# Second weight-staging phase: staging slots reopened over the mixer's buffers, part of one FFN slab split on ACT and DVE, and per-tile waits before the last matmul

A Trainium2 kernel in raw Bass, reviewed for correctness before it was run.

## The reference

~~~python
import numpy as np
import jax
import jax.numpy as jnp
def _softmax(x, axis=-1):
    return jax.nn.softmax(x, axis=axis)
def _gelu(x):
    return jax.nn.gelu(x, approximate=True)
def _silu(x):
    return jax.nn.silu(x)
def _sigmoid(x):
    return jax.nn.sigmoid(x)
def _layernorm(x, axis=-1, eps=1e-05):
    m = jnp.mean(x, axis=axis, keepdims=True)
    v = jnp.var(x, axis=axis, keepdims=True)
    return (x - m) / jnp.sqrt(v + eps)
def _scatter_add(tgt, idx, src, axis=0):
    return tgt.at[idx].add(src)
def _segment_sum(src, seg, n):
    return jax.ops.segment_sum(src, seg, n)
kernel_name = 'mk_gps_d1_gnn_r8_85a073'
def setup_inputs(seed: int=0):
    np.random.seed(seed)
    _w = jnp.asarray
    def _rec_inputs():
        import jax
        import jax.numpy as jnp
        _gk = jax.random.key(seed)
        x = -6.415e-05 + 1 * jax.random.normal(jax.random.fold_in(_gk, 1), (1250, 1024), jnp.float32)
        _s = jax.random.randint(jax.random.fold_in(_gk, 2), (20000,), 0, 1250, jnp.int32)
        _d = jax.random.randint(jax.random.fold_in(_gk, 3), (20000,), 0, 1250, jnp.int32)
        _loop = jnp.arange(1250, dtype=jnp.int32)
        src = jnp.concatenate([_s, _d, _loop])
        dst = jnp.concatenate([_d, _s, _loop])
        _o = jnp.argsort(dst, stable=True)
        src = src[_o]
        dst = dst[_o]
        return (x, src, dst)
    x, src, dst = _rec_inputs()
    def _L0_gnn_setup():
        import jax, jax.numpy as jnp
        import numpy as np
        N_NODES = 1250
        N_EDGES = 20000
        DIM = 1024
        key = jax.random.key(seed)
        k1, k2, k3 = jax.random.split(key, 3)
        x = jax.random.normal(k1, (N_NODES, DIM), dtype=jnp.float32)
        edge_index = jax.random.randint(k2, (2, N_EDGES), 0, N_NODES, dtype=jnp.int64)
        W = jax.random.normal(k3, (DIM, DIM), dtype=jnp.float32) * (1.0 / np.sqrt(DIM))
        b = jnp.zeros((DIM,), dtype=jnp.float32)
        return {'x': x, 'edge_index': edge_index, 'W': W, 'b': b}
    _L0_gnn_all = _L0_gnn_setup()
    _L0_gnn_in = {k: v for k, v in _L0_gnn_all.items() if k in ('W', 'b')}
    del _L0_gnn_all
    def _L0_mix_setup():
        import jax, jax.numpy as jnp
        import numpy as np
        NUM_HEADS = 16
        EPS = 1e-06
        def elu_plus_one(x):
            return jax.nn.elu(x) + 1.0
        key = jax.random.key(seed)
        ks = jax.random.split(key, 9)
        B, L, E = (4, 512, 1024)
        s = 1.0 / np.sqrt(E)
        return {'query': jax.random.normal(ks[0], (B, L, E), jnp.float32), 'Wq': jax.random.normal(ks[1], (E, E), jnp.float32) * s, 'bq': jax.random.normal(ks[2], (E,), jnp.float32) * 0.01, 'Wk': jax.random.normal(ks[3], (E, E), jnp.float32) * s, 'bk': jax.random.normal(ks[4], (E,), jnp.float32) * 0.01, 'Wv': jax.random.normal(ks[5], (E, E), jnp.float32) * s, 'bv': jax.random.normal(ks[6], (E,), jnp.float32) * 0.01, 'Wo': jax.random.normal(ks[7], (E, E), jnp.float32) * s, 'bo': jax.random.normal(ks[8], (E,), jnp.float32) * 0.01}
    _L0_mix_all = _L0_mix_setup()
    _L0_mix_in = {k: v for k, v in _L0_mix_all.items() if k in ('Wq', 'bq', 'Wk', 'bk', 'Wv', 'bv', 'Wo', 'bo')}
    del _L0_mix_all
    def _L0_ffn_setup():
        import jax, jax.numpy as jnp
        import numpy as np
        D_IN, D_HID = (1024, 512)
        def _ternary(key, shape):
            return jax.random.randint(key, shape, -1, 2).astype(jnp.float32)
        def _tlin(x, w, s):
            return jnp.einsum('bsi,oi->bso', x, w) * s
        key = jax.random.key(seed)
        ks = jax.random.split(key, 12)
        inv = lambda fan: 1.0 / np.sqrt(fan).astype(np.float32)
        return {'x': jax.random.normal(ks[0], (4, 256, D_IN), dtype=jnp.float32), 'w1_w': _ternary(ks[1], (D_HID, D_IN)), 'w1_s': jax.random.uniform(ks[2], (D_HID,), dtype=jnp.float32) * inv(D_IN), 'w2_w': _ternary(ks[3], (D_HID, D_IN)), 'w2_s': jax.random.uniform(ks[4], (D_HID,), dtype=jnp.float32) * inv(D_IN), 'h1_w': _ternary(ks[5], (D_HID, D_HID)), 'h1_s': jax.random.uniform(ks[6], (D_HID,), dtype=jnp.float32) * inv(D_HID), 'h2_w': _ternary(ks[7], (D_HID, D_HID)), 'h2_s': jax.random.uniform(ks[8], (D_HID,), dtype=jnp.float32) * inv(D_HID), 'w3_w': _ternary(ks[9], (D_IN, D_HID)), 'w3_s': jax.random.uniform(ks[10], (D_IN,), dtype=jnp.float32) * inv(D_HID)}
    _L0_ffn_all = _L0_ffn_setup()
    _L0_ffn_in = {k: v for k, v in _L0_ffn_all.items() if k in ('w1_w', 'w1_s', 'w2_w', 'w2_s', 'h1_w', 'h1_s', 'h2_w', 'h2_s', 'w3_w', 'w3_s')}
    del _L0_ffn_all
    return {'x': x, 'src': src, 'dst': dst, 'L0_gnn_W': _L0_gnn_in['W'], 'L0_gnn_b': _L0_gnn_in['b'], 'L0_mix_Wq': _L0_mix_in['Wq'], 'L0_mix_bq': _L0_mix_in['bq'], 'L0_mix_Wk': _L0_mix_in['Wk'], 'L0_mix_bk': _L0_mix_in['bk'], 'L0_mix_Wv': _L0_mix_in['Wv'], 'L0_mix_bv': _L0_mix_in['bv'], 'L0_mix_Wo': _L0_mix_in['Wo'], 'L0_mix_bo': _L0_mix_in['bo'], 'L0_ffn_w1_w': _L0_ffn_in['w1_w'], 'L0_ffn_w1_s': _L0_ffn_in['w1_s'], 'L0_ffn_w2_w': _L0_ffn_in['w2_w'], 'L0_ffn_w2_s': _L0_ffn_in['w2_s'], 'L0_ffn_h1_w': _L0_ffn_in['h1_w'], 'L0_ffn_h1_s': _L0_ffn_in['h1_s'], 'L0_ffn_h2_w': _L0_ffn_in['h2_w'], 'L0_ffn_h2_s': _L0_ffn_in['h2_s'], 'L0_ffn_w3_w': _L0_ffn_in['w3_w'], 'L0_ffn_w3_s': _L0_ffn_in['w3_s']}
def reference(x, src, dst, L0_gnn_W, L0_gnn_b, L0_mix_Wq, L0_mix_bq, L0_mix_Wk, L0_mix_bk, L0_mix_Wv, L0_mix_bv, L0_mix_Wo, L0_mix_bo, L0_ffn_w1_w, L0_ffn_w1_s, L0_ffn_w2_w, L0_ffn_w2_s, L0_ffn_h1_w, L0_ffn_h1_s, L0_ffn_h2_w, L0_ffn_h2_s, L0_ffn_w3_w, L0_ffn_w3_s):
    import jax
    import jax.numpy as jnp
    def _L0_gnn_ref(x, edge_index, W, b):
        import jax, jax.numpy as jnp
        import numpy as np
        N_NODES = 1250
        N_EDGES = 20000
        DIM = 1024
        n = x.shape[0]
        loops = jnp.arange(n, dtype=edge_index.dtype)
        src = jnp.concatenate([edge_index[0], loops])
        dst = jnp.concatenate([edge_index[1], loops])
        deg = jax.ops.segment_sum(jnp.ones_like(dst, dtype=x.dtype), dst, num_segments=n)
        dinv = jnp.where(deg > 0, jax.lax.rsqrt(deg), jnp.zeros_like(deg))
        norm = dinv[src] * dinv[dst]
        h = x @ W
        msg = h[src] * norm[:, None]
        out = jax.ops.segment_sum(msg, dst, num_segments=n) + b
        return jax.nn.relu(out)
    def _L0_mix_ref(query, Wq, bq, Wk, bk, Wv, bv, Wo, bo):
        import jax, jax.numpy as jnp
        import numpy as np
        NUM_HEADS = 16
        EPS = 1e-06
        def elu_plus_one(x):
            return jax.nn.elu(x) + 1.0
        B, L, E = query.shape
        H = NUM_HEADS
        d = E // H
        def proj(x, W, b):
            return jnp.einsum('ble,fe->blf', x, W) + b
        def heads(x):
            return x.reshape(B, L, H, d).transpose(0, 2, 1, 3)
        Q = heads(proj(query, Wq, bq))
        K = heads(proj(query, Wk, bk))
        V = heads(proj(query, Wv, bv))
        phiQ = elu_plus_one(Q)
        phiK = elu_plus_one(K)
        S = jnp.einsum('bhki,bhkj->bhij', phiK, V)
        Z = phiK.sum(axis=-2)
        num = jnp.einsum('bhqi,bhij->bhqj', phiQ, S)
        denom = jnp.einsum('bhqi,bhi->bhq', phiQ, Z)[..., None] + EPS
        context = (num / denom).transpose(0, 2, 1, 3).reshape(B, L, E)
        return jnp.einsum('ble,fe->blf', context, Wo) + bo
    def _L0_ffn_ref(x, w1_w, w1_s, w2_w, w2_s, h1_w, h1_s, h2_w, h2_s, w3_w, w3_s):
        import jax, jax.numpy as jnp
        import numpy as np
        D_IN, D_HID = (1024, 512)
        def _ternary(key, shape):
            return jax.random.randint(key, shape, -1, 2).astype(jnp.float32)
        def _tlin(x, w, s):
            return jnp.einsum('bsi,oi->bso', x, w) * s
        h = jax.nn.silu(_tlin(x, w1_w, w1_s)) * _tlin(x, w2_w, w2_s)
        h = jax.nn.gelu(_tlin(h, h1_w, h1_s), approximate=False)
        h = jax.nn.gelu(_tlin(h, h2_w, h2_s), approximate=False)
        return _tlin(h, w3_w, w3_s)
    edge_index = jnp.stack([src, dst])
    xn = _layernorm(x, axis=-1)
    x = x + _L0_gnn_ref(xn, edge_index, L0_gnn_W, L0_gnn_b) + _L0_mix_ref(xn[None], L0_mix_Wq, L0_mix_bq, L0_mix_Wk, L0_mix_bk, L0_mix_Wv, L0_mix_bv, L0_mix_Wo, L0_mix_bo)[0]
    x = x + _L0_ffn_ref(_layernorm(x, axis=-1)[None], L0_ffn_w1_w, L0_ffn_w1_s, L0_ffn_w2_w, L0_ffn_w2_s, L0_ffn_h1_w, L0_ffn_h1_s, L0_ffn_h2_w, L0_ffn_h2_s, L0_ffn_w3_w, L0_ffn_w3_s)[0]
    return x
_drawn_inputs = setup_inputs
def setup_inputs(seed=0):
    import zlib
    import numpy as np
    out = dict(_drawn_inputs(seed))
    spreads = {'L0_gnn_b': (0.0, 0.1)}
    factors = {}
    for name, (base, spread) in spreads.items():
        noise = np.random.default_rng([zlib.crc32(name.encode()), seed]).standard_normal(out[name].shape)
        drawn = base * np.exp(spread * noise) if base else spread * noise
        out[name] = jnp.asarray(drawn.astype(out[name].dtype))
    for name, factor in factors.items():
        out[name] = (out[name] * factor).astype(out[name].dtype)
    return out
~~~

## The kernel before

This version passed the check below.

Parts that the change does not touch are left out, as marked.

~~~python
from contextlib import ExitStack
import concourse.bass as bass
from concourse import mybir
F32 = mybir.dt.float32
F32R = mybir.dt.float32r
BF16 = mybir.dt.bfloat16
F16 = mybir.dt.float16
I32 = mybir.dt.int32
U16 = mybir.dt.uint16
I16 = mybir.dt.int16
ALU = mybir.AluOpType
ACT = mybir.ActivationFunctionType
AX = mybir.AxisListType
RMAX = bass.bass_isa.ReduceOp.max
P = 128
N = 1250
D = 1024
HID = 512
E = 41250
NT = -(-N // P)
KD = D // P
KH = HID // P
HALF = 512
NCH = -(-E // P)
ROWS_P, ROWS_T = 108, 3
NCH_PAD = 336
STATIC_CHUNKS = 6
EXTRA_CHUNKS = 2
EX_COL = 64
PAIRS = STATIC_CHUNKS // 2
OH_BUFS = 3
KEY_BUFS = 4
WIN = 16
WCOLS = WIN * NT
NWIN = NT * P // WIN
WPT = P // WIN
CHUNKS = [(0, 418), (418, 416), (834, 416)]
RING = 10
PHI_BUFS = 3
STAGE_A = 10
STAGE_B = 4
HI_ACT = 64
LO_POOL = 10
LO_DVE = 40
WO_BUFS = 4
PH_BUFS = 3
XR_BUFS = 3
EXACT_COUNT = 4096
LN_EPS = 1e-5
DEN_EPS = 1e-6
NEVER = 2000
BIG = 400.0
KV0, Q0, G0, M0, A0, B0, C0, D0, E0 = 0, 32, 48, 64, 72, 80, 88, 92, 96
NSLICE = 104
GATED = [(2 * s + f, c) for s in range(2) for c in range(3) for f in range(2)]
def rows(t):
    return min(P, N - t * P)
def units():
    u = [("kv", s, t) for s in range(4) for t in range(NT)]
    u += [("q", 0, 0), ("z", 0), ("z", 1)]
    u += [("q", f, c) for f in range(KD) for c in range(3) if f or c]
    u += [("h", 0, t) for t in range(NT)]
    u += [("agg", 0, t) for t in range(NT)]
    u += [("h", 1, t) for t in range(NT)]
    u += [("m", 0, p) for p in range(KD)]
    u += [("agg", 1, t) for t in range(NT)]
    u += [("mix", 0, t) for t in range(2)]
    u += [("m", 1, p) for p in range(KD)]
    u += [("mix", 0, t) for t in range(2, NT)]
    u += [("mix", 1, t) for t in range(NT)]
    for f, c in GATED:
        u += [("a", f, c), ("b", f, c)]
    u += [("g1", f, c) for c in range(3) for f in range(KH)]
    u += [("g2", f, c) for c in range(3) for f in range(KH)]
    u += [("y", t, h) for t in range(NT) for h in range(2)]
    return {name: i for i, name in enumerate(u)}
UNIT = units()
NBANK = 3
SLAB_END = {KV0 + KD * s + KD - 1: UNIT["kv", s, NT - 1] for s in range(4)}
SLAB_END.update({Q0 + KD - 1: UNIT["q", 3, 2], Q0 + 2 * KD - 1: UNIT["q", 7, 2]})
SLAB_END.update({G0 + KD * (h + 1) - 1: UNIT["h", h, NT - 1] for h in range(2)})
SLAB_END.update({M0 + KD - 1: UNIT["mix", 0, NT - 1], A0 + KD - 1: UNIT["b", 1, 2], B0 + KD - 1: UNIT["b", 3, 2],
                 C0 + KH - 1: UNIT["g1", KH - 1, 2], D0 + KH - 1: UNIT["g2", KH - 1, 2]})
def windows_of(step):
    if 10 <= step < 37:
        return list(range(3 * (step - 10), min(3 * (step - 9), NWIN)))
    return []
def sums_of(step):
    return step + 1 + (step + 1) // NT
def tile_ended(step):
    return [w // WPT for w in windows_of(step) if w % WPT == WPT - 1]
def build(nc, x, src_cols, dst_cols, dst_rows, wslices, wo, bkv, bq, gb, bo, scales, w3s, out):
    with ExitStack() as ctx:
        def sb(name, shape, dt, where=ctx):
            return where.enter_context(nc.sbuf_tensor(name, shape, dt))
        def sem(name):
            return ctx.enter_context(nc.semaphore(name))
        PS = ctx.enter_context(nc.psum_tensor("PS", [P, 8, 512], F32))
        act_t = sb("act_t", [P, 2, KD, N], F32R)
        ring = sb("ring", [P, RING, 2, 512], F32R)
        stage = sb("stage", [P, STAGE_B, 512], F32)
        ident = sb("ident", [P, P], F32)
        ones = sb("ones", [P, P], F32)
# ... lines 104 to 106 left out
        bq_sb = sb("bq_sb", [P, KD], F32)
        scl = sb("scl", [P, 4, KH], F32)
        cmx = sb("cmx", [P, 16], F32)
        stats = sb("stats", [P, 2, 12], F32)
# ... lines 111 to 116 left out
        with ExitStack() as r1:
            stage_x = sb("stage_x", [P, STAGE_A - STAGE_B, 512], F32, r1)
        wo_sb = sb("wo_sb", [P, WO_BUFS, 512], F32)
        ph_in = sb("ph_in", [P, PH_BUFS, 418], F32)
# ... lines 121 to 180 left out
        phin_d = nc.dram_tensor("phin_d", [KD, P, N], F32, kind="Internal").ap()
        ct_d = nc.dram_tensor("ct_d", [NT, P, NT * P], U16, kind="Internal").ap()
        x1_d = nc.dram_tensor("x1_d", [N, D], F32, kind="Internal").ap()
        x2_d = nc.dram_tensor("x2_d", [N, D], F32, kind="Internal").ap()
        acc_full = sem("acc_full")
        acc_free = [sem(f"acc_free{b}") for b in range(NBANK)]
        stage_in = [sem(f"stage_in{i}") for i in range(STAGE_A)]
        w_hi = sem("w_hi")
        w_ready = sem("w_ready")
# ... lines 190 to 251 left out
        ph_hi = sem("ph_hi")
        ph_lo = sem("ph_lo")
        xr_in = [sem(f"xr_in{i}") for i in range(2 * NT)]
        x2_stored = [sem(f"x2_stored{i}") for i in range(2)]
# ... lines 256 to 259 left out
        g_hi = sem("g_hi")
        g_lo = sem("g_lo")
        y_in = [sem(f"y_in{i}") for i in range(XR_BUFS)]
        y_ready = sem("y_ready")
        y_stored = [sem(f"y_stored{i}") for i in range(XR_BUFS)]
        dve_chain = sem("dve_chain")
        pool_chain = sem("pool_chain")
        def bank(i):
            return i % NBANK
        def wait_read(eng, i):
            eng.wait_ge(acc_free[bank(i)], i // NBANK + 1)
        def wait_full(eng, i):
            eng.wait_ge(acc_full, i + 1)
        def slice_ready(k):
            return k + 1 if k < M0 else k + 1 - KD
        def wait_released(eng, k):
            if k in SLAB_END:
                wait_full(eng, SLAB_END[k])
            else:
                eng.wait_ge(w_used, k + 1 - sum(e < k for e in SLAB_END))
        def slot(k):
            return k % RING
        slices = list(range(M0)) + list(range(A0, NSLICE))
        def stage_slot(n):
            return n % STAGE_A if n < HI_ACT else n % STAGE_B
        stage_uses = [[n for n in range(len(slices)) if stage_slot(n) == i] for i in range(STAGE_A)]
        def stage_buf(n):
            i = stage_slot(n)
            return stage[:, i, :] if i < STAGE_B else stage_x[:, i - STAGE_B, :]
        def loads_freed_by(n):
            uses = stage_uses[stage_slot(n)]
            i = uses.index(n) + 1
            return uses[i:i + 1]
        def weight_hi(eng, copy, n):
            k = slices[n]
            i = stage_slot(n)
            eng.wait_ge(stage_in[i], 16 * (stage_uses[i].index(n) + 1))
            if k >= RING:
                wait_released(eng, k - RING)
            copy(ring[:, slot(k), 0, :], stage_buf(n)).then_inc(w_hi, 1)
        def weight_lo(eng, n):
            k = slices[n]
            eng.wait_ge(w_hi, n + 1)
            if n:
                eng.wait_ge(w_ready, n)
            eng.tensor_tensor(ring[:, slot(k), 1, :], stage_buf(n),
                              ring[:, slot(k), 0, :].bitcast(F32), ALU.subtract).then_inc(w_ready, 1)
        def xrows(d, t):
            return d[t * P:t * P + rows(t), :]
        block = ctx.enter_context(nc.Block())
        @block.sync
        def _(sp):
            sp.dma_start(xrow[:, 0, :], xrows(x, 0)).then_inc(x_in[0], 16)
            sp.dma_start(xrow[:, 1, :], xrows(x, 1)).then_inc(x_in[1], 16)
            sp.dma_start(e_src[:], src_cols).then_inc(edges_in, 16)
            sp.dma_start(e_dst[:], dst_cols).then_inc(edges_in, 16)
            sp.dma_start(d_rows[0:ROWS_P], dst_rows).then_inc(edges_in, 16)
# ... lines 317 to 341 left out
            for step in range(64):
                if step in (NT + 1, 2 * NT + 1):
                    kvb_load(step // NT + 1)
                for dt in (tile_ended(step - 1) if step >= 1 else []):
                    sp.wait_ge(ct_ready, dt + 1)
                    sp.dma_start(ct_d[dt], ctile[:, dt % 2].rearrange("p a b -> p (a b)")).then_inc(ct_stored[dt % 2], 16)
                    if dt + KEY_BUFS < NT:
                        keys_load(dt + KEY_BUFS)
                if step >= 40 and (step - 40) % 3 == 2 and (step - 40) // 3 >= 1:
                    phin_store((step - 40) // 3 - 1)
            phin_store(KD - 1)
            for b in range(PHI_BUFS):
                sp.wait_ge(phin_stored[b], 16 * len(range(b, KD, PHI_BUFS)))
            for b in range(2):
                sp.wait_ge(ct_stored[b], 16 * NT // 2)
# ... lines 357 to 377 left out
            def ph_load(i):
                if i >= PH_BUFS:
                    sp.wait_ge(ph_lo, i - PH_BUFS + 1)
                f, c = divmod(i, 3)
                o, n = CHUNKS[c]
                sp.dma_start(ph_in[:, i % PH_BUFS, 0:n], phin_d[f, :, o:o + n]).then_inc(ph_loaded[i % PH_BUFS], 16)
            ctu_load(0)
# ... lines 385 to 387 left out
            xh_load(1)
            sp.wait_ge(w_ready, HI_ACT)
            for p in range(WO_BUFS):
                wo_load(p)
# ... lines 392 to 412 left out
            def xr_load(i):
                half, t = divmod(i, NT)
                b = i % XR_BUFS
                if i >= XR_BUFS:
                    j = i - XR_BUFS
                    if j < NT:
                        sp.wait_ge(x2h_stored[j % 2], 16 * (j // 2 + 1))
                    else:
                        sp.wait_ge(x2_stored[j % 2], 16 * ((j - NT) // 2 + 1))
                        sp.wait_ge(xn_ready, NT + j - NT + 1)
                if half == 0:
                    sp.dma_start(xr[0:rows(t), b, 0:512], x1_d[t * P:t * P + rows(t), 0:512]).then_inc(xr_in[i], 16)
                else:
                    sp.wait_ge(x2h_stored[t % 2], 16 * (t // 2 + 1))
                    sp.dma_start(xr[0:rows(t), b, 0:512], x2_d[t * P:t * P + rows(t), 0:512]).then_inc(xr_in[i], 16)
# ... lines 428 to 430 left out
            for i in range(2 * NT):
# ... lines 432 to 437 left out
                sp.dma_start(x2_d[t * P:t * P + rows(t), cols], xr[0:rows(t), i % XR_BUFS, cols]).then_inc(
                    (x2_stored if half else x2h_stored)[i % 2], 16)
                if i + XR_BUFS < 2 * NT:
                    xr_load(i + XR_BUFS)
# ... lines 442 to 448 left out
            for t in range(XR_BUFS):
                y_load(t)
            for t in range(NT):
                sp.wait_ge(y_ready, 2 * t + 2)
                sp.dma_start(xrows(out, t), xr[0:rows(t), t % XR_BUFS, :]).then_inc(y_stored[t % XR_BUFS], 16)
                if t + XR_BUFS < NT:
                    y_load(t + XR_BUFS)
            for b in range(XR_BUFS):
                sp.wait_ge(y_stored[b], 16 * len(range(b, NT, XR_BUFS)))
        @block.gpsimd
        def _(pool):
            chain = [0]
            def link(ins):
                chain[0] += 1
                ins.then_inc(pool_chain, 1)
                pool.wait_ge(pool_chain, chain[0])
            def load(n):
                pool.dma_start(stage_buf(n), wslices[n]).then_inc(stage_in[stage_slot(n)], 16)
            for n in range(STAGE_A):
                load(n)
            link(nc.gpsimd.memset(ident[:], 0.0))
            nc.gpsimd.affine_select(out=ident[:], in_=ident[:], compare_op=ALU.not_equal, fill=1.0, base=0,
                                    pattern=[[-1, P]], channel_multiplier=1).then_inc(consts, 1)
            def weights(n):
                if n >= HI_ACT:
                    weight_hi(pool, nc.gpsimd.tensor_copy, n)
                if n < LO_POOL or n >= LO_DVE:
                    weight_lo(nc.gpsimd, n)
                for m in loads_freed_by(n):
                    pool.wait_ge(w_ready, n + 1)
                    load(m)
            for n in range(8):
                weights(n)
            link(nc.gpsimd.memset(eps_sb, DEN_EPS))
            nc.gpsimd.memset(ones[:], 1.0).then_inc(consts, 1)
            nc.gpsimd.memset(st_blk[:], 0.0).then_inc(consts, 1)
            nc.gpsimd.iota(iota_i[:], [[1, WCOLS]], base=0, channel_multiplier=0).then_inc(consts, 1)
            nc.gpsimd.iota(d_id[:, 0, :], [[1, ROWS_T]], base=1, channel_multiplier=ROWS_T,
                           allow_small_or_imprecise_dtypes=True).then_inc(consts, 1)
            nc.gpsimd.iota(d_id[:, 1, :], [[-1, ROWS_T]], base=int(BIG), channel_multiplier=-ROWS_T,
                           allow_small_or_imprecise_dtypes=True).then_inc(consts, 1)
            nc.gpsimd.iota(thr[:], [[WIN, NWIN]], base=0, channel_multiplier=0,
                           allow_small_or_imprecise_dtypes=True).then_inc(consts, 1)
            pool.wait_ge(score_ready, 1)
            nc.gpsimd.partition_all_reduce(sall[:], smax[:], P, RMAX).then_inc(bounds_max, 1)
            for n in range(8, 42):
                weights(n)
            pool.wait_ge(cmx_ready, 1)
            nc.gpsimd.partition_all_reduce(cmx[:, 12:13], cmx[:, 11:12], P, RMAX).then_inc(cmx_all, 1)
            for n in range(42, len(slices)):
                weights(n)
        @block.scalar
        def _(act):
            def ln_root(i):
                act.wait_ge(var_ready, i + 1)
                nc.scalar.activation(ln[0:rows(i % NT), i % 2, 1:2], ln[0:rows(i % NT), i % 2, 0:1],
                                     ACT.Sqrt).then_inc(std_ready, 1)
            def ln_apply(i):
                t = i % NT
                r = rows(t)
                act.wait_ge(rstd_ready, i + 1)
                if i >= 2:
                    act.wait_ge(tr_done, 2 * (i - 1))
                if i < NT:
                    to, of = xn[0:r, i % 2, :], xrow[0:r, i % 2, :]
                else:
                    to, of = xn2[0:r, i % 2, :], xr[0:r, i % XR_BUFS, :]
                nc.scalar.activation(to, of, ACT.Identity, bias=ln[0:r, i % 2, 5:6],
                                     scale=ln[0:r, i % 2, 4:5]).then_inc(xn_ready, 1)
            def transposed_hi(i):
                t = i % NT
                for g in range(2):
                    act.wait_ge(tr_done, 2 * i + g + 1)
                    nc.scalar.activation(
# ... lines 523 to 525 left out
            def adj_out(w):
                dt, j = divmod(w, WPT)
                act.wait_ge(adj_done, w + 1)
                if j == 0 and dt >= 2:
                    act.wait_ge(ct_stored[dt % 2], 16 * (dt // 2))
                    act.wait_ge(csum_ready, dt - 1)
                nc.scalar.activation(
                    ctile[:, dt % 2, :, j * WIN:(j + 1) * WIN],
                    PS[:, 5 + w % 2, 0:WCOLS].rearrange("p (a b) -> p b a", a=WIN),
                    ACT.Copy).then_inc(cnt_ready, 1)
            def hi(n):
                weight_hi(act, lambda o, i: nc.scalar.activation(o, i, ACT.Copy), n)
            ln_root(0)
            hi(0)
            hi(1)
            ln_apply(0)
            hi(2)
            hi(3)
            transposed_hi(0)
            ln_root(1)
            hi(4)
            hi(5)
            ln_apply(1)
            for n in range(6, 10):
                hi(n)
            for step in range(40):
                r = rows(step % NT)
# ... lines 553 to 557 left out
                if step % NT == NT - 1:
                    for n in range(step // NT * KD + 10, step // NT * KD + 16):
                        hi(n)
                counted = windows_of(step - 1) if step else []
                for w in counted[:1]:
                    adj_out(w)
# ... lines 564 to 572 left out
                if step % NT == NT - 1:
                    for n in range(step // NT * KD + 16, step // NT * KD + 18):
                        hi(n)
            act.wait_ge(deg_copied, 1)
            nc.scalar.activation(deg[:, 1, :], deg[:, 0, :], ACT.Sqrt).then_inc(root_deg, 1)
# ... lines 578 to 592 left out
            def den_copy(i):
                n = CHUNKS[i % 3][1]
                act.wait_ge(den_done, i + 1)
                if i >= 2:
# ... lines 597 to 600 left out
            for i in range(24):
                f, c = divmod(i, 3)
                n = CHUNKS[c][1]
                u = UNIT["q", f, c]
                if i % 12 == 11:
                    for k in range(42 + 8 * (i // 12), 48 + 8 * (i // 12)):
                        hi(k)
                act.wait_ge(qmin_ready, i + 1)
                nc.scalar.activation(qmin[:, i % 2, 0:n], qmin[:, i % 2, 0:n], ACT.Exp).then_inc(qact_ready, 1)
# ... lines 610 to 617 left out
                if i % 12 == 11:
                    for k in range(48 + 8 * (i // 12), 50 + 8 * (i // 12)):
                        hi(k)
            def h_out(half, t):
                u = UNIT["h", half, t]
# ... lines 623 to 635 left out
            for t in range(NT):
                if t == NT - 1:
                    for n in range(58, HI_ACT):
                        hi(n)
                h_out(0, t)
                if t < 2:
# ... lines 642 to 650 left out
            def m_out(half, p):
                u = UNIT["m", half, p]
                wait_full(act, u)
                to = m1[:, 0, p, :] if half else ring[:, slot(M0 + p), 0, :]
                nc.scalar.activation(to, PS[:, bank(u), :], ACT.Copy).then_inc(m_hi, 1)
            wait_full(act, UNIT["h", 1, NT - 1])
            for p in range(KD):
                m_out(0, p)
            def ph_split(i):
                f, c = divmod(i, 3)
                o, n = CHUNKS[c]
                act.wait_ge(ph_loaded[i % PH_BUFS], 16 * (i // PH_BUFS + 1))
                nc.scalar.activation(act_t[:, 0, f, o:o + n], ph_in[:, i % PH_BUFS, 0:n], ACT.Copy).then_inc(ph_hi, 1)
            for t in range(NT):
                for i in range(3 * t, min(3 * t + 3, 3 * KD)):
                    ph_split(i)
                if t + 2 < NT:
                    cf_out(NT + t + 2)
            wait_full(act, UNIT["agg", 1, NT - 1])
            for p in range(KD):
                m_out(1, p)
            for t in range(NT):
                ln_root(NT + t)
                if t >= 1:
                    transposed_hi(NT + t - 1)
                ln_apply(NT + t)
            for i, (f, c) in enumerate(GATED):
                o, n = CHUNKS[c]
                u = UNIT["a", f, c]
                wait_full(act, u)
                if i >= 2:
                    wait_read(act, UNIT["b", *GATED[i - 2]])
                nc.scalar.activation(sil[:, i % 2, 0:n], PS[:, bank(u), 0:n], ACT.Silu,
                                     scale=scl[:, 0, f:f + 1]).then_inc(acc_free[bank(u)], 1)
                if i == 0:
                    transposed_hi(2 * NT - 1)
                wait_read(act, UNIT["b", f, c])
                nc.scalar.activation(hid_t[:, 0, f, o:o + n], hb[:, i % 2, 0:n], ACT.Copy).then_inc(hid_hi, 1)
            for g in range(2):
                for i in range(12):
                    c, f = divmod(i, KH)
                    o, n = CHUNKS[c]
                    u = UNIT[("g1", "g2")[g], f, c]
                    j = 12 * g + i
                    wait_full(act, u)
                    if j == 0:
                        act.wait_ge(hid_lo, 12)
                    if j >= 2:
                        act.wait_ge(g_lo, j - 1)
                    nc.scalar.activation(hb[:, i % 2, 0:n], PS[:, bank(u), 0:n], ACT.Gelu,
                                         scale=scl[:, 2 + g, f:f + 1]).then_inc(acc_free[bank(u)], 1)
                    wait_read(act, u)
                    to = hid_t if g else act_t
                    nc.scalar.activation(to[:, 0, f, o:o + n], hb[:, i % 2, 0:n], ACT.Copy).then_inc(g_hi, 1)
        @block.vector
        def _(dve):
            chain = [0]
            def link(ins):
                chain[0] += 1
                ins.then_inc(dve_chain, 1)
                dve.wait_ge(dve_chain, chain[0])
            def ln_stats(i):
                t = i % NT
                r = rows(t)
                src = xrow[0:r, i % 2, :] if i < NT else xr[0:r, i % XR_BUFS, :]
                for g in range(2):
                    link(dve.bn_stats(stats[0:r, i % 2, 6 * g:6 * g + 6], src[:, 512 * g:512 * g + 512]))
# ... lines 718 to 720 left out
            def newton(v, root, y, tmp, tmp2, last):
# ... lines 722 to 724 left out
                link(dve.tensor_scalar(tmp, tmp2, -0.5, 1.5, ALU.mult, ALU.add))
                return dve.tensor_tensor(last, y, tmp, ALU.mult)
            def ln_finish(i):
                r = rows(i % NT)
# ... lines 729 to 744 left out
            def edge_list():
# ... lines 746 to 763 left out
                for t in range(ROWS_T):
                    lo, hi = score[a, 0, :, t], score[a, 1, :, t]
                    link(dve.tensor_scalar(lo, thr[a], d_rng[a, 0, t:t + 1], None, ALU.is_ge))
                    link(dve.scalar_tensor_tensor(lo, thr[a], d_rng[a, 1, t:t + 1], lo, ALU.is_le, ALU.mult))
                    link(dve.tensor_scalar(hi, lo, d_id[a, 0, t:t + 1], None, ALU.mult))
                    link(dve.tensor_scalar(lo, lo, d_id[a, 1, t:t + 1], None, ALU.mult))
                dve.tensor_reduce(smax[a].rearrange("p (a b) -> p a b", a=2), score[a], AX.X, ALU.max).then_inc(score_ready, 1)
# ... lines 771 to 779 left out
            def first_chunk(w):
                return dve.value_load(bounds[0:1, w:w + 1], min_val=0, max_val=NCH)
            def end_chunk(w):
                return dve.value_load(bounds[0:1, NWIN + w:NWIN + w + 1], min_val=0, max_val=NCH + 1)
            trips = dve.alloc_register("extra_trips")
            dve.reg_mov(trips, 0)
# ... lines 786 to 925 left out
            def den_invert(i):
                n = CHUNKS[i % 3][1]
                dve.wait_ge(den_read, i + 1)
                dve.reciprocal(rec[:, i % 2, 0:n], rec[:, i % 2, 0:n]).then_inc(rec_ready, 1)
            def den_apply(i):
                f, c = divmod(i, 3)
                o, n = CHUNKS[c]
                dve.wait_ge(rec_ready, i + 1)
                dve.wait_ge(phiq_ready, i + 1)
# ... lines 935 to 980 left out
            def m_lo(half, p):
                u = UNIT["m", half, p]
                dve.wait_ge(m_hi, KD * half + p + 1)
                if half:
                    to, hi = m1[:, 1, p, :], m1[:, 0, p, :]
                else:
                    to, hi = ring[:, slot(M0 + p), 1, :], ring[:, slot(M0 + p), 0, :]
                dve.tensor_tensor(to, PS[:, bank(u), :], hi.bitcast(F32), ALU.subtract).then_inc(acc_free[bank(u)], 1)
            for p in range(KD):
                m_lo(0, p)
            for t in range(NT):
                for i in range(3 * t, min(3 * t + 3, 3 * KD)):
                    f, c = divmod(i, 3)
                    o, n = CHUNKS[c]
                    dve.wait_ge(ph_hi, i + 1)
                    dve.tensor_tensor(act_t[:, 1, f, o:o + n], ph_in[:, i % PH_BUFS, 0:n],
                                      act_t[:, 0, f, o:o + n].bitcast(F32), ALU.subtract).then_inc(ph_lo, 1)
                agg_out(NT + t)
                if t + 1 < NT:
                    c_lo(NT + t + 1)
            def mix_out(i):
                half, t = divmod(i, NT)
                r = rows(t)
                u = UNIT["mix", half, t]
                wait_full(dve, u)
                dve.wait_ge(xr_in[i], 32 if half else 16)
                a = xr[0:r, i % XR_BUFS, 512 * half:512 * half + 512]
                dve.tensor_tensor(a, PS[0:r, bank(u), :], a, ALU.add).then_inc(acc_free[bank(u)], 1)
                wait_read(dve, u)
            for t in range(NT):
                if t == 2:
                    for p in range(KD):
                        m_lo(1, p)
                mix_out(t)
            for t in range(NT):
                mix_out(NT + t)
                ln_stats(NT + t)
                if 1 <= t < NT - 1:
                    transposed_lo(NT + t - 1)
                ln_finish(NT + t)
            transposed_lo(2 * NT - 2)
            transposed_lo(2 * NT - 1)
            for i, (f, c) in enumerate(GATED):
                o, n = CHUNKS[c]
                ua, ub = UNIT["a", f, c], UNIT["b", f, c]
                wait_read(dve, ua)
                wait_full(dve, ub)
                dve.scalar_tensor_tensor(hb[:, i % 2, 0:n], PS[:, bank(ub), 0:n], scl[:, 1, f:f + 1],
                                         sil[:, i % 2, 0:n], ALU.mult, ALU.mult).then_inc(acc_free[bank(ub)], 1)
                dve.wait_ge(hid_hi, i + 1)
                dve.tensor_tensor(hid_t[:, 1, f, o:o + n], hb[:, i % 2, 0:n], hid_t[:, 0, f, o:o + n].bitcast(F32),
                                  ALU.subtract).then_inc(hid_lo, 1)
            for j in range(24):
                g, i = divmod(j, 12)
                c, f = divmod(i, KH)
                o, n = CHUNKS[c]
                u = UNIT[("g1", "g2")[g], f, c]
                to = hid_t if g else act_t
                dve.wait_ge(g_hi, j + 1)
                dve.tensor_tensor(to[:, 1, f, o:o + n], hb[:, i % 2, 0:n], to[:, 0, f, o:o + n].bitcast(F32),
                                  ALU.subtract).then_inc(g_lo, 1)
            dve.wait_ge(w3s_in, 16)
            for t in range(NT):
                r = rows(t)
                dve.wait_ge(y_in[t % XR_BUFS], 16 * (t // XR_BUFS + 1))
                for h in range(2):
                    u = UNIT["y", t, h]
                    wait_full(dve, u)
                    o = slice(512 * h, 512 * h + 512)
                    dve.tensor_tensor(xn2[0:r, h, 0:512], PS[0:r, bank(u), :], w3s_sb[0:r, o], ALU.mult).then_inc(acc_free[bank(u)], 1)
# ... lines 1051 to 1054 left out
        def _(pe):
            def open_unit(u):
                if u >= NBANK:
                    pe.wait_ge(acc_free[bank(u)], u // NBANK)
                return bank(u)
            def transpose_tile(i):
                t = i % NT
                r = rows(t)
                src = xn if i < NT else xn2
                pe.wait_ge(xn_ready, i + 1)
                if i >= 1:
# ... lines 1066 to 1072 left out
            def node_rows(hl, k, t):
                return act_t[:, hl, k, t * P:t * P + rows(t)]
            def gemm_rows(u, t, k0, first, last):
                b = open_unit(u)
                out_ap = PS[0:rows(t), b, :]
                for k in range(KD):
# ... lines 1079 to 1082 left out
                    ins = pe.matmul(out_ap, node_rows(0, k, t), ring[:, slot(k0 + k), 1, :], start=False, stop=(k == KD - 1))
                    if last and k < KD - 1:
                        ins.then_inc(w_used, 1)
                ins.then_inc(acc_full, 1)
            def kv_sum(step):
# ... lines 1088 to 1091 left out
                for p in range(2):
                    o = 256 * (s % 2) + P * p
                    ins = pe.matmul(PS[:, 3 + s // 2, o:o + P], vt[0:r, step % 2, P * p:P * (p + 1)],
                                    phik[0:r, step % 2, P * p:P * (p + 1)], start=(t == 0 and p == 0),
                                    stop=False, skip_group_check=True)
                ins.then_inc(s_done, 1)
# ... lines 1098 to 1194 left out
            for i in range(24):
                f, c = divmod(i, 3)
                gemm_cols(UNIT["q", f, c], f % 4, c, Q0 + KD * (f // 4), KD, act_t, f % 4 == 0 and c == 0,
                          f % 4 == 3 and c == 2)
                if i == 0:
                    key_sums()
# ... lines 1201 to 1203 left out
            for half in range(2):
                for t in range(NT):
                    u = UNIT["h", half, t]
                    gemm_rows(u, t, G0 + KD * half, t == 0, t == NT - 1)
                    if half == 0 and t < 2:
                        denominator(22 + t)
                if half:
                    for p in range(KD):
# ... lines 1212 to 1215 left out
                        pe.matmul(PS[:, b, :], st_blk[:, p, :], wo_sb[:, p % WO_BUFS, :], start=True, stop=True).then_inc(acc_full, 1)
                else:
                    pe.wait_ge(big_ready, 1)
                    pe_big = pe.value_load(big_i[0:1, 0:1], min_val=0, max_val=2 * E)
# ... lines 1220 to 1242 left out
            def mix(half, t):
# ... lines 1244 to 1246 left out
                for k in range(KD):
                    m = [m1[:, hl, k, :] if half else ring[:, slot(M0 + k), hl, :] for hl in range(2)]
                    pe.matmul(out_ap, node_rows(0, k, t), m[0], start=(k == 0), stop=False)
                    pe.matmul(out_ap, node_rows(1, k, t), m[0], start=False, stop=False)
                    ins = pe.matmul(out_ap, node_rows(0, k, t), m[1], start=False, stop=(k == KD - 1))
                    if half == 0 and t == NT - 1 and k < KD - 1:
                        ins.then_inc(w_used, 1)
                ins.then_inc(acc_full, 1)
            pe.wait_ge(ph_lo, 3 * KD)
            for p in range(KD):
                wait_read(pe, UNIT["m", 0, p])
# ... lines 1258 to 1265 left out
                mix(0, t)
            for p in range(KD):
                wait_read(pe, UNIT["m", 1, p])
            for t in range(NT):
                mix(1, t)
                if t >= 1:
                    transpose_tile(NT + t - 1)
            for i, (f, c) in enumerate(GATED):
                k0 = A0 if f < 2 else B0
                o, n = CHUNKS[c]
                pe.wait_ge(tr_lo, 2 * NT + 2 * (-(-(o + n) // P)))
                gemm_cols(UNIT["a", f, c], f % 2, c, k0, KD, act_t, f % 2 == 0 and c == 0, False)
                if i == 0:
                    transpose_tile(2 * NT - 1)
                gemm_cols(UNIT["b", f, c], 2 + f % 2, c, k0, KD, act_t, False, f % 2 == 1 and c == 2)
            for g in range(2):
                for c in range(3):
                    if g == 0:
                        pe.wait_ge(hid_lo, 6 + 2 * (c + 1))
                    else:
                        pe.wait_ge(g_lo, KH * (c + 1))
                    for f in range(KH):
                        gemm_cols(UNIT[("g1", "g2")[g], f, c], f, c, (C0, D0)[g], KH, act_t if g else hid_t,
                                  c == 0 and f == 0, c == 2 and f == KH - 1)
            pe.wait_ge(g_lo, 24)
            for t in range(NT):
                for h in range(2):
                    u = UNIT["y", t, h]
                    b = open_unit(u)
                    out_ap = PS[0:rows(t), b, :]
                    for k in range(KH):
                        s = slot(E0 + KH * h + k)
                        if t == 0:
                            pe.wait_ge(w_ready, slice_ready(E0 + KH * h + k))
                        lhs = [hid_t[:, hl, k, t * P:t * P + rows(t)] for hl in range(2)]
                        pe.matmul(out_ap, lhs[0], ring[:, s, 0, :], start=(k == 0), stop=False)
                        pe.matmul(out_ap, lhs[1], ring[:, s, 0, :], start=False, stop=False)
                        ins = pe.matmul(out_ap, lhs[0], ring[:, s, 1, :], start=False, stop=(k == KH - 1))
                    ins.then_inc(acc_full, 1)
_OUT = ((N, D), "float32")
def kernel(**inputs):
    import numpy as np
    import concourse.bacc as _bacc
    from concourse.bass_utils import run_bass_kernel_spmd as _run
    g = {k: np.asarray(v) for k, v in inputs.items()}
    wk, wv, wq, wo = (g[f"L0_mix_W{c}"].T for c in "kvqo")
    kv = [np.concatenate([wk[:, 256 * s:256 * s + 256], wv[:, 256 * s:256 * s + 256]], 1) for s in range(4)]
    slabs = kv + [wq[:, :512], wq[:, 512:], g["L0_gnn_W"][:, :512], g["L0_gnn_W"][:, 512:]]
    w3 = g["L0_ffn_w3_w"].T
    w1, w2 = g["L0_ffn_w1_w"].T, g["L0_ffn_w2_w"].T
    slabs += [np.concatenate([w1[:, 256 * s:256 * s + 256], w2[:, 256 * s:256 * s + 256]], 1) for s in range(2)]
# ... lines 1317 to 1323 left out
    a = {
# ... lines 1325 to 1333 left out
        "bo": g["L0_mix_bo"].reshape(1, D),
        "scales": np.stack([g[f"L0_ffn_{n}_s"].reshape(KH, P).T for n in ("w1", "w2", "h1", "h2")], 1),
        "w3s": g["L0_ffn_w3_s"].reshape(1, D),
    }
    nc = _bacc.Bacc("TRN2", target_bir_lowering=False, num_devices=1, dynamic_dma_scratch_size=8192)
    arrays, args = {}, []
    for name, v in a.items():
        v = np.ascontiguousarray(v)
        arrays[f"in_{name}_dram"] = v
        args.append(nc.dram_tensor(f"in_{name}_dram", v.shape, mybir.dt.from_np(v.dtype), kind="ExternalInput").ap())
    args.append(nc.dram_tensor("out_0_dram", _OUT[0], F32, kind="ExternalOutput").ap())
    build(nc, *args)
    r = _run(nc, [arrays], core_ids=[0])
    return r.results[0]["out_0_dram"]
~~~

## The change

Late in the kernel, weight staging has only four slots, and Pool does both halves of every hi/lo split, so the second gated slab arrives late. The change reopens the six `stage_x` slots for staging index 72 onward, once `wo_sb` and `ph_in`, which lie over them, are finished with. Indices 74–79, whose ring slots come free during the last pass over the first gated slab, are split on ACT (hi) and DVE (lo) at `i == 5`. The output matmul also starts each node tile as soon as the hidden columns it needs are ready, instead of waiting for all 24 steps.

~~~diff
--- before.py
+++ after.py
@@ -41,8 +41,10 @@
 STAGE_B = 4
 HI_ACT = 64
 LO_POOL = 10
 LO_DVE = 40
+SECOND = 72
+BY_HAND = range(74, 80)
 WO_BUFS = 4
 PH_BUFS = 3
 XR_BUFS = 3
 EXACT_COUNT = 4096
@@ -280,17 +282,19 @@
         def slot(k):
             return k % RING
         slices = list(range(M0)) + list(range(A0, NSLICE))
         def stage_slot(n):
-            return n % STAGE_A if n < HI_ACT else n % STAGE_B
+            if HI_ACT <= n < SECOND:
+                return n % STAGE_B
+            return n % STAGE_A if n < HI_ACT else (n - SECOND) % STAGE_A
         stage_uses = [[n for n in range(len(slices)) if stage_slot(n) == i] for i in range(STAGE_A)]
         def stage_buf(n):
             i = stage_slot(n)
             return stage[:, i, :] if i < STAGE_B else stage_x[:, i - STAGE_B, :]
         def loads_freed_by(n):
             uses = stage_uses[stage_slot(n)]
             i = uses.index(n) + 1
-            return uses[i:i + 1]
+            return [m for m in uses[i:i + 1] if not n < SECOND <= m or stage_slot(m) < STAGE_B]
         def weight_hi(eng, copy, n):
             k = slices[n]
             i = stage_slot(n)
             eng.wait_ge(stage_in[i], 16 * (stage_uses[i].index(n) + 1))
@@ -469,11 +473,11 @@
             link(nc.gpsimd.memset(ident[:], 0.0))
             nc.gpsimd.affine_select(out=ident[:], in_=ident[:], compare_op=ALU.not_equal, fill=1.0, base=0,
                                     pattern=[[-1, P]], channel_multiplier=1).then_inc(consts, 1)
             def weights(n):
-                if n >= HI_ACT:
+                if n >= HI_ACT and n not in BY_HAND:
                     weight_hi(pool, nc.gpsimd.tensor_copy, n)
-                if n < LO_POOL or n >= LO_DVE:
+                if n < LO_POOL or LO_DVE <= n and n not in BY_HAND:
                     weight_lo(nc.gpsimd, n)
                 for m in loads_freed_by(n):
                     pool.wait_ge(w_ready, n + 1)
                     load(m)
@@ -494,9 +498,15 @@
             for n in range(8, 42):
                 weights(n)
             pool.wait_ge(cmx_ready, 1)
             nc.gpsimd.partition_all_reduce(cmx[:, 12:13], cmx[:, 11:12], P, RMAX).then_inc(cmx_all, 1)
-            for n in range(42, len(slices)):
+            for n in range(42, HI_ACT + 2):
+                weights(n)
+            pool.wait_ge(ph_lo, 3 * KD)
+            wait_full(pool, UNIT["m", 1, KD - 1])
+            for n in range(SECOND + STAGE_B, SECOND + STAGE_A):
+                load(n)
+            for n in range(HI_ACT + 2, len(slices)):
                 weights(n)
         @block.scalar
         def _(act):
             def ln_root(i):
@@ -683,8 +693,11 @@
                 nc.scalar.activation(sil[:, i % 2, 0:n], PS[:, bank(u), 0:n], ACT.Silu,
                                      scale=scl[:, 0, f:f + 1]).then_inc(acc_free[bank(u)], 1)
                 if i == 0:
                     transposed_hi(2 * NT - 1)
+                if i == 5:
+                    for k in BY_HAND:
+                        hi(k)
                 wait_read(act, UNIT["b", f, c])
                 nc.scalar.activation(hid_t[:, 0, f, o:o + n], hb[:, i % 2, 0:n], ACT.Copy).then_inc(hid_hi, 1)
             for g in range(2):
                 for i in range(12):
@@ -1022,8 +1035,11 @@
             transposed_lo(2 * NT - 1)
             for i, (f, c) in enumerate(GATED):
                 o, n = CHUNKS[c]
                 ua, ub = UNIT["a", f, c], UNIT["b", f, c]
+                if i == 5:
+                    for k in BY_HAND:
+                        weight_lo(dve, k)
                 wait_read(dve, ua)
                 wait_full(dve, ub)
                 dve.scalar_tensor_tensor(hb[:, i % 2, 0:n], PS[:, bank(ub), 0:n], scl[:, 1, f:f + 1],
                                          sil[:, i % 2, 0:n], ALU.mult, ALU.mult).then_inc(acc_free[bank(ub)], 1)
@@ -1286,10 +1302,10 @@
                         pe.wait_ge(g_lo, KH * (c + 1))
                     for f in range(KH):
                         gemm_cols(UNIT[("g1", "g2")[g], f, c], f, c, (C0, D0)[g], KH, act_t if g else hid_t,
                                   c == 0 and f == 0, c == 2 and f == KH - 1)
-            pe.wait_ge(g_lo, 24)
-            for t in range(NT):
+            for t in range(NT):
+                pe.wait_ge(g_lo, 12 + KH * (1 + sum(t * P + rows(t) > CHUNKS[c][0] for c in (1, 2))))
                 for h in range(2):
                     u = UNIT["y", t, h]
                     b = open_unit(u)
                     out_ap = PS[0:rows(t), b, :]
~~~

## The check

The check is the build for the chip, then a run in the instruction-level simulator with its race detector on. The run must end, and the outputs must be finite and agree with the reference within bounds. The ways it can end:

A. it passes
B. a data race: two accesses to the same memory (SBUF, PSUM or DRAM) that nothing orders, a PSUM bank conflict among them
C. a semaphore race: a wait that different increments can meet, or an increment or clear that is not ordered with a wait and can change what the wait sees
D. deadlock or hang: instructions wait on each other for ever, whether the build finds the cycle, the simulator stops, or the run times out
E. NaN or inf turns up in an output or on the way
F. wrong values: finite, but they differ from the reference by more than the check allows
G. a read of memory that was never written or still holds another tile's data, or an access out of bounds
H. the build refuses the kernel: no space, an operand or instruction that the hardware rules do not allow, or a check of the builder such as low-precision accumulation
I. the chip stops the program with an error

## The review, before the run

**Slices and slots.** Index n ≥ 64 is slice n+8, so BY_HAND 74–79 is slices 82–87, in ring slots 2–7. The new `stage_slot` gives 72–75 → 0–3, 76–81 → 4–9, 82–85 → 0–3, 86–91 → 4–9 and 92–95 → 0–3. `loads_freed_by` skips 54–59 → 76–81, and the explicit loop loads exactly those six. Every index is loaded once. The `stage_in` targets agree: 74 is the tenth use of slot 2 (160), and 80 is the seventh of slot 8 (112).

**`stage_x` over `wo_sb` and `ph_in`.** `stage_x` takes 12288 bytes per partition. `wo_sb` takes 8192 and `ph_in` 5016, so those two cover it. `pool.wait_ge(ph_lo, 3 * KD)` follows every `ph_in` read, since lo follows hi. `wait_full(pool, UNIT["m", 1, KD - 1])` follows the last `wo_sb` matmul. Safe.

**Deadlock.** Pool's new wait stands before index 66, whose slot needs slice 64 released by `mix(0, 9)`. That comes after m(1), so no cycle forms. ACT's hi(74..79) needs slices 72–77 released, `w_used` 64–69. These increments come from PE inside b(1,2). That unit needs only a(0,2)'s bank, which ACT freed at i = 4. DVE's lo needs those hi copies and Pool's lo(73). PE does not need DVE's i = 5 to finish b(1,2). No cycle.

**`w_ready`.** Every `weight_lo` waits `w_ready >= n`, so increments from Pool, DVE and Pool again are serial. Safe.

**`w_hi`.** This deserves the least trust. `weight_hi` never waits for the preceding hi copy. Before the change there was one handover, ACT 63 to Pool 64, and Pool's lo(63) closed it by waiting `w_hi >= 64`. Now there are three.

- ACT 79 → Pool 80 is closed. `weights(79)` waits `w_ready >= 80` before load 89, and DVE's lo(79) had waited `w_hi >= 80`.
- Pool 73 → ACT 74 has no such link. hi(74) waits for `stage_in[2]`, and load 74 is issued by `weights(70)`. It also waits for slice 72's release, `w_used >= 64`. PE's last weight wait before that is `slice_ready(79)` = 72, which means lo(71). Neither wait covers Pool's hi(72) or hi(73).

ACT's other waits in the gated loop lead to PE and DVE. DVE first waits on `w_ready >= 74` in its own i = 5 block, which ACT does not wait for. ACT's increment for 74 is therefore unordered with Pool's increments for 72 and 73.

Pool's `eng.wait_ge(w_hi, n + 1)` in lo(72) asks for 73. Pool's hi(72) can supply that, and so can ACT's hi(74). In the second case lo(72) may subtract a ring word that its own copy has not yet written.

By time the order almost surely holds. Pool does 66–73 straight after `mix(0, 9)`, while PE still has ten `mix(1, t)` units and most of the gated slab ahead. Values should then be right, but a race detector that asks for ordering should object to the semaphore.

**Ring slots 2–7.** Each is released by slice k−10 before ACT writes, and DVE inherits that through `w_hi`. Safe.

**Output phase.** The `g_lo` targets are 16 for t ≤ 2, 20 for t = 3–5 and 24 from t = 6. The tile ends 384, 512 and 896 against chunk starts 418 and 834 confirm them. PE reads `hid_t` columns disjoint from those ACT and DVE still write. Safe.

**Banks.** `open_unit` and the `acc_free` counts are unchanged. Safe.

**Numerics and build.** ACT copy to float32r and DVE subtract are the operations already used for earlier slices. No new allocation is made.

Chances: A 27%, B 5%, C 59%, D 4%, E 0.5%, F 2%, G 1.5%, H 0.5%, I 0.5%.

Forecast: C

## The result

The version failed with a semaphore race.

~~~text
SemaphoreRace: Activation (I-3305) increments semaphore 114:w_hi from 74 to 75 and is not ordered after Pool (I-2077)'s wait for it >= 73, which can be met by Pool (I-2075) (incremented it to 73) and also by this update: on hardware the wait may pass after either.
~~~

## The repair

A later version passed the same check. Against the failing version:

~~~diff
--- before.py
+++ after.py
@@ -689,18 +689,19 @@
                 u = UNIT["a", f, c]
                 wait_full(act, u)
                 if i >= 2:
                     wait_read(act, UNIT["b", *GATED[i - 2]])
                 nc.scalar.activation(sil[:, i % 2, 0:n], PS[:, bank(u), 0:n], ACT.Silu,
                                      scale=scl[:, 0, f:f + 1]).then_inc(acc_free[bank(u)], 1)
                 if i == 0:
                     transposed_hi(2 * NT - 1)
                 if i == 5:
+                    act.wait_ge(w_ready, BY_HAND[0])
                     for k in BY_HAND:
                         hi(k)
                 wait_read(act, UNIT["b", f, c])
                 nc.scalar.activation(hid_t[:, 0, f, o:o + n], hb[:, i % 2, 0:n], ACT.Copy).then_inc(hid_hi, 1)
             for g in range(2):
                 for i in range(12):
                     c, f = divmod(i, KH)
                     o, n = CHUNKS[c]
                     u = UNIT[("g1", "g2")[g], f, c]
~~~

## Why

**The two sides of the handover.** `w_hi` counts hi copies, and every `weight_hi` ends in `.then_inc(w_hi, 1)`. `weight_lo` identifies its own copy only by the count, `eng.wait_ge(w_hi, n + 1)`. That is sound only while the increments arrive in the order of n.

In the version before the change, ACT made copies 0–63 and Pool made all later ones. At that single handover, Pool's own lo(63) waited for `w_hi >= 64` before Pool's hi(64). The change makes `BY_HAND = range(74, 80)` ACT's, so the count passes from Pool to ACT at 74 and back to Pool at 80.

**The arithmetic of the message.**
- Pool's hi(72) raises `w_hi` to 73, and lo(72) on Pool waits for 73.
- Pool's hi(73) raises it to 74.
- ACT's first copy under `if i == 5:` is hi(74), which raises it from 74 to 75.

These are the values in the tool's text. ACT's increment is also an update that could raise `w_hi` to 73 if it came before Pool's copies.

**What ACT waits for before hi(74).**
- `stage_in[2]`: load 74 is issued by `weights(70)` after lo(70).
- The release of slice 72, `w_used >= 64`: PE supplies it in b(1,2). The weights PE uses by then are slices 72–79, so `slice_ready(79)` = 72 reaches lo(71) and no further.
- The banks in the gated loop lead back to PE and to DVE's earlier trips. DVE's own wait on `w_ready >= 74` is in its lo(74), which ACT does not wait for.

Nothing here follows Pool's wait in lo(72). By the same reasoning lo(73)'s wait for 74 is exposed too, though the tool's message names only the wait for 73.

**The repair.** Its one line, `act.wait_ge(w_ready, BY_HAND[0])`, makes ACT wait for `w_ready >= 74`. That count is reached by lo(73), because each `weight_lo` after lo(0) first waits `eng.wait_ge(w_ready, n)`. Pool reaches lo(73) after its waits for 73 and 74 on `w_hi`, and lo(73) itself needs both hi copies. ACT's increment therefore follows both waits.

The new wait is not ambiguous. The next increment of `w_ready`, by DVE's lo(74), needs hi(74), which now stands behind it.

This is a real order between the engines, so it cures the fault and does more than silence the check. It closes no cycle: lo(73) needs staged data and slots 0 and 1, which held slices 70 and 71 and are released by the end of `mix(0, 9)`, and Pool's earlier waits, on `ph_lo` and for m(1,7), are met by then too.

**What the repair leaves alone.** The new slot map, the loads over `wo_sb` and `ph_in`, DVE's lo copies, the ACT-to-Pool handover at 80 and the per-tile `g_lo` waits are unchanged, and they passed with it. They were not the cause.

**What is not settled.** The simulated values rose in the intended order (73 by Pool, 75 by ACT), so the report is of a missing order, and no wait was seen to pass early. How much time separates hi(72) from hi(74), and what the added wait costs, is not shown.

## On a chip

Harm is possible in principle but not shown: if ACT's hi(74) incremented first, Pool's wait in lo(72) would no longer prove that hi(72) had finished. By the code, Pool still issues hi(72) before lo(72), and the Trainium skill's "GPSIMD Engine Reference" has each core serve its own 16 partitions and describes stale reads only of partitions written by a different core, so wrong bytes are not established. PE would also have to run most of the gated slab while Pool was still held at hi(72), and no run above shows that.

## The review in hindsight

The forecast and the named place were right. The deciding step was to list what ACT's hi(74) waits for and follow each wait back to Pool: "PE's last weight wait before that is `slice_ready(79)` = 72, which means lo(71). Neither wait covers Pool's hi(72) or hi(73)." With that, the review gave the wait for 73 in lo(72) and the two updates that can meet it, which are the pair in the tool's message.

It also separated the two new handovers, showing with `w_ready >= 80` and `w_hi >= 80` that the return from ACT to Pool is ordered. The repair touches only the other handover.

One statement went further than was checked: "lo(72) may subtract a ring word that its own copy has not yet written". Copy and subtract are issued in order by the same engine over the same partitions. A wait that passes early therefore removes the proof of completion, but it does not by itself show a stale read.

## What to carry to other kernels

When work counted by one semaphore moves to another engine, check every handover of the increments, in both directions. Check that the new engine's first increment is ordered after the old engine's increments and after each pending wait that it could meet out of turn, on whichever engine that wait stands, as well as after its own data and its free slot. A chain of waits that ends one or two items short, here at lo(71) instead of lo(73), leaves the count ambiguous even when the simulated order comes out as intended.
